# Attention pipeline rescheduled: deeper exp/split buffering, row maximum split into single-bank half-rows, and new step positions for the side work on every engine

A Trainium2 kernel in raw Bass, reviewed for correctness before it was run.

## The reference

~~~python
import numpy as np
import jax
import jax.numpy as jnp
def _softmax(x, axis=-1):
    return jax.nn.softmax(x, axis=axis)
def _gelu(x):
    return jax.nn.gelu(x, approximate=True)
def _silu(x):
    return jax.nn.silu(x)
def _sigmoid(x):
    return jax.nn.sigmoid(x)
def _layernorm(x, axis=-1, eps=1e-5):
    m = jnp.mean(x, axis=axis, keepdims=True)
    v = jnp.var(x, axis=axis, keepdims=True)
    return (x - m) / jnp.sqrt(v + eps)
def _scatter_add(tgt, idx, src, axis=0):
    return tgt.at[idx].add(src)
def _segment_sum(src, seg, n):
    return jax.ops.segment_sum(src, seg, n)
kernel_name = 'mk_conv_seq_d2_conv_nchw512_606141'
def setup_inputs(seed: int = 0):
    np.random.seed(seed)
    _w = jnp.asarray
    def _rec_inputs():
        import jax
        import jax.numpy as jnp
        _gk = jax.random.key(seed)
        x = 7.22e-05 + 1 * jax.random.normal(jax.random.fold_in(_gk, 1), (16, 512, 32, 32), jnp.float32)
        return x
    x = _rec_inputs()
    def _L0_conv_setup():
        import jax, jax.numpy as jnp
        import numpy as np
        N_HEADS = 8
        D_K = 64
        SCALE = D_K ** (-0.5)
        key = jax.random.key(seed)
        k1, k2, k3, k4, k5 = jax.random.split(key, 5)
        C = 512
        inner = N_HEADS * D_K
        return {'x': jax.random.normal(k1, (16, C, 32, 32), dtype=jnp.float32), 'W_qkv': jax.random.normal(k2, (C, 3 * inner), dtype=jnp.float32) * C ** (-0.5), 'b_qkv': jax.random.normal(k3, (3 * inner,), dtype=jnp.float32) * 0.02, 'W_out': jax.random.normal(k4, (inner, C), dtype=jnp.float32) * inner ** (-0.5), 'b_out': jax.random.normal(k5, (C,), dtype=jnp.float32) * 0.02}
    _L0_conv_all = _L0_conv_setup()
    _L0_conv_in = {k: v for k, v in _L0_conv_all.items() if k in ('W_qkv', 'b_qkv', 'W_out', 'b_out', )}
    del _L0_conv_all
    def _L1_conv_setup():
        import jax, jax.numpy as jnp
        import numpy as np
        BN_EPS = 1e-05
        def relu6(v):
            return jnp.clip(v, 0.0, 6.0)
        key = jax.random.key(seed)
        ks = jax.random.split(key, 7)
        C, R = (512, 128)
        B, H, W = (8, 128, 128)
        x = jax.random.normal(ks[0], (B, C, H, W), dtype=jnp.float32)
        w_guide = jax.random.normal(ks[1], (R, C), dtype=jnp.float32) * (1.0 / np.sqrt(C))
        w_fuse = jax.random.normal(ks[2], (C, R), dtype=jnp.float32) * (1.0 / np.sqrt(R))
        bn_gamma = jax.random.normal(ks[3], (C,), dtype=jnp.float32) * 0.1 + 1.0
        bn_beta = jax.random.normal(ks[4], (C,), dtype=jnp.float32) * 0.1
        bn_mean = jax.random.normal(ks[5], (C,), dtype=jnp.float32) * 0.1
        bn_var = jax.random.uniform(ks[6], (C,), dtype=jnp.float32, minval=0.5, maxval=1.5)
        return {'x': x, 'w_guide': w_guide, 'w_fuse': w_fuse, 'bn_gamma': bn_gamma, 'bn_beta': bn_beta, 'bn_mean': bn_mean, 'bn_var': bn_var}
    _L1_conv_all = _L1_conv_setup()
    _L1_conv_in = {k: v for k, v in _L1_conv_all.items() if k in ('w_guide', 'w_fuse', 'bn_gamma', 'bn_beta', 'bn_mean', 'bn_var', )}
    del _L1_conv_all
    return {
        "x": x,
        "L0_conv_W_qkv": _L0_conv_in["W_qkv"],
        "L0_conv_b_qkv": _L0_conv_in["b_qkv"],
        "L0_conv_W_out": _L0_conv_in["W_out"],
        "L0_conv_b_out": _L0_conv_in["b_out"],
        "L1_conv_w_guide": _L1_conv_in["w_guide"],
        "L1_conv_w_fuse": _L1_conv_in["w_fuse"],
        "L1_conv_bn_gamma": _L1_conv_in["bn_gamma"],
        "L1_conv_bn_beta": _L1_conv_in["bn_beta"],
        "L1_conv_bn_mean": _L1_conv_in["bn_mean"],
        "L1_conv_bn_var": _L1_conv_in["bn_var"],
    }
def reference(x, L0_conv_W_qkv, L0_conv_b_qkv, L0_conv_W_out, L0_conv_b_out, L1_conv_w_guide, L1_conv_w_fuse, L1_conv_bn_gamma, L1_conv_bn_beta, L1_conv_bn_mean, L1_conv_bn_var):
    import jax
    import jax.numpy as jnp
    def _L0_conv_ref(x, W_qkv, b_qkv, W_out, b_out):
        import jax, jax.numpy as jnp
        import numpy as np
        N_HEADS = 8
        D_K = 64
        SCALE = D_K ** (-0.5)
        B, C, H, W = x.shape
        N = H * W
        xt = x.reshape(B, C, N).transpose(0, 2, 1)
        qkv = (xt @ W_qkv + b_qkv).reshape(B, N, N_HEADS, 3 * D_K)
        q, k, v = jnp.split(qkv, 3, axis=-1)
        attn = jnp.einsum('bihd,bjhd->bhij', q, k) * SCALE
        attn = jax.nn.softmax(attn, axis=-1)
        res = jnp.einsum('bhij,bjhd->bihd', attn, v).reshape(B, N, N_HEADS * D_K)
        res = res @ W_out + b_out + xt
        return res.transpose(0, 2, 1).reshape(B, C, H, W)
    def _L1_conv_ref(x, w_guide, w_fuse, bn_gamma, bn_beta, bn_mean, bn_var):
        import jax, jax.numpy as jnp
        import numpy as np
        BN_EPS = 1e-05
        def relu6(v):
            return jnp.clip(v, 0.0, 6.0)
        y = jnp.mean(x, axis=(2, 3))
        y = relu6(jnp.einsum('rc,bc->br', w_guide, y))
        y = jnp.einsum('cr,br->bc', w_fuse, y)
        inv_std = jax.lax.rsqrt(bn_var + BN_EPS)
        y = relu6((y - bn_mean) * inv_std * bn_gamma + bn_beta)
        return x + y[:, :, None, None]
    def _gn(v, G=32, eps=1e-5):
        B_, C_, H_, W_ = v.shape
        g = v.reshape(B_, G, C_ // G, H_, W_)
        m = jnp.mean(g, axis=(2, 3, 4), keepdims=True)
        s = jnp.var(g, axis=(2, 3, 4), keepdims=True)
        return ((g - m) / jnp.sqrt(s + eps)).reshape(v.shape)
    def _ln_c(v, eps=1e-6):
        m = jnp.mean(v, axis=1, keepdims=True)
        s = jnp.var(v, axis=1, keepdims=True)
        return (v - m) / jnp.sqrt(s + eps)
    def _ln_t(v, eps=1e-5):
        m = jnp.mean(v, axis=-1, keepdims=True)
        s = jnp.var(v, axis=-1, keepdims=True)
        return (v - m) / jnp.sqrt(s + eps)
    def _to_tokens(v):
        B_, C_, H_, W_ = v.shape
        return v.reshape(B_, C_, H_ * W_).transpose(0, 2, 1)
    def _from_tokens(t, like):
        B_, C_, H_, W_ = like.shape
        return t.transpose(0, 2, 1).reshape(B_, C_, H_, W_)
    x = _L0_conv_ref(x, L0_conv_W_qkv, L0_conv_b_qkv, L0_conv_W_out, L0_conv_b_out)
    x = _L1_conv_ref(x, L1_conv_w_guide, L1_conv_w_fuse, L1_conv_bn_gamma, L1_conv_bn_beta, L1_conv_bn_mean, L1_conv_bn_var)
    return x
_drawn_inputs = setup_inputs
def setup_inputs(seed=0):
    import zlib
    import numpy as np
    out = dict(_drawn_inputs(seed))
    spreads = {}
    factors = {'L1_conv_bn_gamma': 7.99, 'L1_conv_bn_var': 4.537}
    for name, (base, spread) in spreads.items():
        noise = np.random.default_rng([zlib.crc32(name.encode()), seed]).standard_normal(out[name].shape)
        drawn = base * np.exp(spread * noise) if base else spread * noise
        out[name] = jnp.asarray(drawn.astype(out[name].dtype))
    for name, factor in factors.items():
        out[name] = (out[name] * factor).astype(out[name].dtype)
    return out
~~~

## The kernel before

This version passed the check below.

Parts that the change does not touch are left out, as marked.

~~~python
from contextlib import ExitStack
import concourse.bass as bass
from concourse import mybir
P = 128
F32 = mybir.dt.float32
F32R = mybir.dt.float32r
ALU = mybir.AluOpType
ACT = mybir.ActivationFunctionType
AX_X = mybir.AxisListType.X
BATCH, C, TOK = 16, 512, 1024
HEADS, DK, RED = 8, 64, 128
CK = C // P
HALF = TOK // 2
KT = TOK // P
PAIRS = HEADS // 2
UNITS = 2 * KT
STEPS = HEADS * UNITS
QKV = 3 * DK
VW = DK + 1
LAG = 2
SCORE_BANKS, HI_BUFS, LO_BUFS, RAW_BUFS = 3, 3, 2, 2
SCALE = DK ** -0.5
BN_EPS = 1e-5
QK_AT = {0: 0, 3: 1}
MAX_AT = {6: 0, 7: 1, 8: 2, 9: 3, 11: 4, 12: 5, 13: 6, 14: 7}
SHIFT1_AT, SHIFT0_AT = 1, 11
OUT_AT = {4: (0, 0), 5: (0, 1), 6: (0, 2), 7: (0, 3), 12: (1, 0), 13: (1, 1), 14: (1, 2), 15: (1, 3)}
POOL_LO = (7, 9, 12, 14)
DEN_AT, RCP_AT, NORM_AT, RES_AT = (10, 2), (12, 4), (15, 7), (0, 8)
X_AT = {6: (5, 8, 11, 14), 7: (1, 4, 7, 10)}
SEAM = [("qk", 0), ("v", 0), ("qk", 1), ("v", 1), ("out", 0, 0), ("v", 2), ("out", 0, 1), ("max", 0),
        ("v", 3), ("out", 0, 2), ("out", 0, 3), ("max", 1), ("v", 4), ("out", 1, 0), ("max", 2),
        ("out", 1, 1), ("v", 5), ("out", 1, 2), ("max", 3), ("out", 1, 3), ("v", 6), ("max", 4),
        ("gate1",), ("v", 7), ("max", 5), ("gate2",), ("max", 6), ("shift",), ("max", 7)]
def seam(ends, begins):
    return [i for i in SEAM if (ends if i[0] in ("out", "gate1", "gate2") else begins)]
def beside(h, u):
    items = []
    if u in QK_AT and h + 1 < HEADS:
        items.append(("qk", h + 1, QK_AT[u]))
    if u == SHIFT1_AT:
        items.append(("shift", h, 1))
    if u in OUT_AT and h % 2 == 0 and h > 0:
        items.append(("out", h // 2 - 1, *OUT_AT[u]))
    if u in MAX_AT and h + 1 < HEADS:
        items.append(("max", h + 1, MAX_AT[u]))
    if u == SHIFT0_AT and h + 1 < HEADS:
        items.append(("shift", h + 1, 0))
    return items
def lo_done(g):
    pool = g % UNITS in POOL_LO
    return pool, sum((i % UNITS in POOL_LO) == pool for i in range(g + 1))
LO_POOL = HEADS * len(POOL_LO)
LO_DVE = STEPS - LO_POOL
def attention_block_kernel(nc, x, w_qkv, b_qkv, w_out, b_out, w_guide, w_fuse, gamma, beta, mean, var, out):
    x_v = x.rearrange("b (k p) h w -> b p k (h w)", p=P)
    out_v = out.rearrange("b (k p) h w -> b p k (h w)", p=P)
    wq_v = w_qkv.rearrange("(k p) n -> p k n", p=P)
    with ExitStack() as ctx:
        def sb(name, shape, dt=F32):
            return ctx.enter_context(nc.sbuf_tensor(name, shape, dt))
        def sem(name):
            return ctx.enter_context(nc.semaphore(name))
# ... lines 64 to 72 left out
        q_both = sb("q_both", [P, 2, TOK], F32R)
        k_twice = sb("k_twice", [P, 2, TOK], F32R)
        k_low = sb("k_low", [P, 2, TOK], F32R)
        q_shift = sb("q_shift", [P, 2, HALF], F32R)
        p_raw = sb("p_raw", [P, RAW_BUFS, HALF])
        p_hi = sb("p_hi", [P, HI_BUFS, HALF], F32R)
        p_lo = sb("p_lo", [P, LO_BUFS, HALF], F32R)
        acc = sb("acc", [P, CK, TOK])
        res_hi = sb("res_hi", [P, TOK], F32R)
        res_lo = sb("res_lo", [P, TOK], F32R)
        den_rows = sb("den_rows", [32, HALF])
        res = sb("res", [P, 2, HALF])
        den_sp = sb("den_sp", [P, HALF // P])
        rcp_sp = sb("rcp_sp", [P, HALF // P])
        top = sb("top", [P, 2, KT])
        top_row = sb("top_row", [4, 2, P], F32R)
        ident = sb("ident", [P, P])
        guide_t = sb("guide_t", [P, CK, RED])
        fuse_t = sb("fuse_t", [P, C])
        b_qk = sb("b_qk", [P, HEADS])
        b_v = sb("b_v", [P, PAIRS])
        b_res = sb("b_res", [P, CK])
        bn = sb("bn", [P, 4, CK])
        bn_scale = sb("bn_scale", [P, CK])
        bn_shift = sb("bn_shift", [P, CK])
        tmp = sb("tmp", [P, 4, CK])
        sums = sb("sums", [P, CK, 2])
# ... lines 100 to 102 left out
        rcp_dram = nc.dram_tensor("rcp_dram", [2, HALF], F32, kind="Internal").ap()
        ps_s = ctx.enter_context(nc.psum_tensor("ps_s", [P, SCORE_BANKS, HALF], F32))
        ps_o = ctx.enter_context(nc.psum_tensor("ps_o", [P, 2, HALF], F32))
        ps_m = ctx.enter_context(nc.psum_tensor("ps_m", [P, 2, HALF], F32))
        ps_p = ctx.enter_context(nc.psum_tensor("ps_p", [P, HALF], F32))
# ... lines 108 to 131 left out
        gate2_ps = sem("gate2_ps")
        qk_hi_done = sem("qk_hi_done")
        v_hi_done = sem("v_hi_done")
        top_row_done = sem("top_row_done")
        p_hi_done = sem("p_hi_done")
        p_raw_done = sem("p_raw_done")
        den_done = sem("den_done")
        res_hi_done = sem("res_hi_done")
        y_done = sem("y_done")
        qk_lo_done = sem("qk_lo_done")
        v_lo_done = sem("v_lo_done")
        max_done = sem("max_done")
        p_lo_dve = sem("p_lo_dve")
        rcp_done = sem("rcp_done")
        norm_done = sem("norm_done")
        out_done = sem("out_done")
        avg_done = sem("avg_done")
        y1_done = sem("y1_done")
        y2_done = sem("y2_done")
        gate_chain = sem("gate_chain")
        p_lo_pool = sem("p_lo_pool")
        res_lo_done = sem("res_lo_done")
        shift_in = [sem("shift_in0"), sem("shift_in1")]
        den_spread = sem("den_spread")
        rcp_out = sem("rcp_out")
        rcp_in = sem("rcp_in")
        stored = sem("stored")
        half_cols = [slice(0, HALF), slice(HALF, TOK)]
        def rows(h):
            return slice(DK * (h % 2), DK * (h % 2) + DK)
        def last(n, m=1):
            return lambda b, i: b * (n * m) + (i + 1) * m
        n_qk = n_shift = n_head_half = last(2 * HEADS)
        n_pair_half = last(2 * PAIRS)
        n_v = last(KT)
        n_max = last(HEADS * KT)
        n_step = last(STEPS)
        n_out = last(PAIRS * 2 * CK)
        n_one = last(1)
        n_x = last(2 * CK)
        n_x_dma = last(2 * CK, 16)
        n_shift_dma = last(HEADS, 32)
        n_head_half_dma = last(2 * HEADS, 16)
        out_i = lambda p, half, m: (p * 2 + half) * CK + m
        block = ctx.enter_context(nc.Block())
        @block.sync
        def _(sp):
            flat = acc[:].rearrange("p k n -> p (k n)")
            def load_first_x(j):
                if j:
                    sp.wait_ge(x_lo_done, j)
                sp.dma_start(x_raw[:, :], x_v[0][:, j // 2, half_cols[j % 2]]).then_inc(x_loaded, 16)
            for part in range(2):
                if part:
# ... lines 186 to 189 left out
                if part == 0:
                    sp.dma_start(bn[:, 0, :], gamma.rearrange("(k p) -> p k", p=P),
                                 allow_slow_non_contiguous=True).then_inc(vec_loaded, 16)
                    sp.dma_start(bn[:, 1, :], beta.rearrange("(k p) -> p k", p=P),
                                 allow_slow_non_contiguous=True).then_inc(vec_loaded, 16)
                    sp.dma_start(bn[:, 2, :], mean.rearrange("(k p) -> p k", p=P),
                                 allow_slow_non_contiguous=True).then_inc(vec_loaded, 16)
                    sp.dma_start(bn[:, 3, :], var.rearrange("(k p) -> p k", p=P),
                                 allow_slow_non_contiguous=True).then_inc(vec_loaded, 16)
                    sp.dma_start(tmp[:, 3, :], b_out.rearrange("(k p) -> p k", p=P),
                                 allow_slow_non_contiguous=True).then_inc(vec_loaded, 16)
                    sp.dma_start(b_qk[:, :], b_qkv.rearrange("(h j) -> j h", j=QKV)[0:P, :],
                                 allow_slow_non_contiguous=True).then_inc(vec_loaded, 16)
                    by_pair = b_qkv.rearrange("(q t j) -> t j q", t=2, j=QKV)
                    for t in range(2):
                        sp.dma_start(b_v[rows(t), :], by_pair[t, P:QKV, :],
                                 allow_slow_non_contiguous=True).then_inc(vec_loaded, 16)
            sp.wait_ge(w_lo_done, 2)
            sp.dma_start(flat[:, 0:PAIRS * C].rearrange("p (q n) -> p q n", q=PAIRS),
                         w_out.rearrange("(q p) n -> p q n", p=P)).then_inc(w_loaded, 16)
            sp.dma_start(flat[:, 2048:2560], w_guide).then_inc(w_loaded, 16)
            sp.dma_start(flat[:, 2560:3072].rearrange("p (k r) -> p k r", k=CK),
                         w_fuse.rearrange("(k p) r -> p k r", p=P)).then_inc(w_loaded, 16)
            def load_x(b, j):
                sp.wait_ge(x_lo_done, n_x(b, j - 1) if j else n_x(b - 1, 2 * CK - 1))
                sp.dma_start(x_raw[:, :], x_v[b][:, j // 2, half_cols[j % 2]]).then_inc(x_loaded, 16)
            def shift_operand(b, h, half):
                sp.wait_ge(top_row_done, n_shift(b, 2 * h + half))
                sp.dma_start(q_shift[0:DK, half, :].bitcast(F32),
                             q_both[0:DK, h % 2, half_cols[half]].bitcast(F32)).then_inc(shift_in[half], 16)
                sp.dma_start(q_shift[DK:DK + 1, half, :].bitcast(F32),
                             top_row[:, half, :].bitcast(F32)).then_inc(shift_in[half], 16)
# ... lines 222 to 232 left out
            def attention(b, has_next):
                chunk = 0
                for h in range(HEADS):
                    for u in range(UNITS):
                        for item in beside(h, u):
                            if item[0] == "shift":
                                shift_operand(b, item[1], item[2])
                        if u == DEN_AT[0]:
                            spread_den(b, h, 0)
                        if u == DEN_AT[1] and h:
                            spread_den(b, h - 1, 1)
                        if u == RCP_AT[0]:
                            spread_rcp(b, h, 0)
                        if u == RCP_AT[1] and h:
                            spread_rcp(b, h - 1, 1)
                        if has_next and h in X_AT and u + 2 in X_AT[h]:
                            load_x(b + 1, chunk)
                            chunk += 1
                        if has_next and h == HEADS - 2 and u == UNITS - 1:
                            load_x(b + 1, chunk)
                            chunk += 1
            def end(b, has_next, items):
                spread_den(b, HEADS - 1, 1)
                spread_rcp(b, HEADS - 1, 1)
                for item in items:
                    if item[0] == "shift":
                        shift_operand(b + 1, 0, 0)
                for m in range(CK):
                    sp.wait_ge(y_done, b * CK + m + 1)
                    sp.dma_start(out_v[b][:, m, :], acc[:, m, :]).then_inc(stored, 16)
                sp.wait_ge(stored, b * (CK * 16) + CK * 16)
# ... lines 264 to 278 left out
        def _(pool):
            nc.gpsimd.memset(ident[:, :], 0.0).then_inc(consts_done, 1)
            nc.gpsimd.memset(v_hi[:, :, :].bitcast(F32), 1.0).then_inc(consts_done, 1)
            nc.gpsimd.memset(v_lo[:, :, :].bitcast(F32), 0.0).then_inc(consts_done, 1)
            pool.wait_ge(consts_done, 3)
            nc.gpsimd.memset(k_low[DK:P, :, :].bitcast(F32), 1.0).then_inc(consts_done, 1)
            pool.wait_ge(consts_done, 4)
            nc.gpsimd.affine_select(out=ident[:, :], in_=ident[:, :], compare_op=ALU.not_equal, fill=1.0,
                                    base=0, pattern=[[-1, P]], channel_multiplier=1).then_inc(consts_done, 1)
            def split_x(b, j):
                pool.wait_ge(x_hi_done, n_x(b, j))
                cols = (slice(None), j // 2, half_cols[j % 2])
                nc.gpsimd.tensor_tensor(out=x_lo[cols], in0=x_raw[:, :], in1=x_hi[cols].bitcast(F32),
                                        op=ALU.subtract).then_inc(x_lo_done, 1)
            def split_res(b, p, half):
                pool.wait_ge(res_hi_done, n_pair_half(b, 2 * p + half))
                nc.gpsimd.tensor_tensor(out=res_lo[:, half_cols[half]], in0=res[:, half, :],
                                        in1=res_hi[:, half_cols[half]].bitcast(F32),
                                        op=ALU.subtract).then_inc(res_lo_done, 1)
            def attention(b, has_next):
                chunk = 0
                for g in range(STEPS):
                    h, u = divmod(g, UNITS)
                    if lo_done(g)[0]:
                        pool.wait_ge(p_raw_done, n_step(b, g))
                        pool.wait_ge(pv_ps, n_step(b, g - LO_BUFS))
                        nc.gpsimd.tensor_tensor(out=p_lo[:, g % LO_BUFS, :], in0=p_raw[:, g % RAW_BUFS, :],
                                                in1=p_hi[:, g % HI_BUFS, :].bitcast(F32),
                                                op=ALU.subtract).then_inc(p_lo_pool, 1)
                    if h and h % 2 == 0 and u in RES_AT:
                        split_res(b, h // 2 - 1, RES_AT.index(u))
                    if has_next and h in X_AT and u in X_AT[h]:
                        split_x(b + 1, chunk)
                        chunk += 1
            def end(b):
                split_res(b, PAIRS - 1, 0)
                split_res(b, PAIRS - 1, 1)
            for j in range(2 * CK):
# ... lines 317 to 323 left out
        def _(act):
# ... lines 325 to 327 left out
            def split_x(b, j):
                act.wait_ge(x_loaded, n_x_dma(b, j))
                nc.scalar.activation(x_hi[:, j // 2, half_cols[j % 2]], x_raw[:, :],
                                     ACT.Copy).then_inc(x_hi_done, 1)
            def qk(b, h, half):
                act.wait_ge(qk_ps, n_qk(b, 2 * h + half))
                cols = (h % 2, half_cols[half])
                nc.scalar.activation(q_both[(slice(0, DK), *cols)], ps_p[0:DK, :], ACT.Identity,
# ... lines 336 to 340 left out
            def v(b, kt):
                act.wait_ge(v_ps, n_v(b, kt))
                nc.scalar.activation(v_hi[:, kt, :].rearrange("p (h j) -> p h j", j=VW)[:, :, 0:DK],
                                     ps_s[:, kt % SCORE_BANKS, :].rearrange("p (h j) -> p h j", j=DK),
                                     ACT.Copy).then_inc(v_hi_done, 1)
            def shift(b, h, half):
                act.wait_ge(shift_ps, n_shift(b, 2 * h + half))
                if h:
# ... lines 349 to 351 left out
            def den(b, h, half):
                i = 2 * h + half
                act.wait_ge(pv_ps, n_step(b, h * UNITS + half * KT + KT - 1))
                if i:
                    act.wait_ge(den_spread, n_head_half_dma(b, i - 1))
                at = DK if h % 2 == 0 else DK - 32
                nc.scalar.activation(den_rows[:, :], ps_o[at:at + 32, half, :], ACT.Copy).then_inc(den_done, 1)
            def split_res(b, p, half):
# ... lines 360 to 362 left out
                nc.scalar.activation(res_hi[:, half_cols[half]], res[:, half, :],
                                     ACT.Copy).then_inc(res_hi_done, 1)
            def attention(b, has_next):
                chunk = 0
                for g in range(STEPS):
                    h, u = divmod(g, UNITS)
                    act.wait_ge(score_ps, n_step(b, g))
                    if g >= HI_BUFS:
                        act.wait_ge(pv_ps, n_step(b, g - HI_BUFS))
                    nc.scalar.activation(p_hi[:, g % HI_BUFS, :], ps_s[:, g % SCORE_BANKS, :], ACT.Exp,
                                         scale=SCALE).then_inc(p_hi_done, 1)
                    if g >= RAW_BUFS:
# ... lines 375 to 377 left out
                        else:
                            act.wait_ge(p_lo_dve, b * LO_DVE + n)
                    nc.scalar.activation(p_raw[:, g % RAW_BUFS, :], ps_s[:, g % SCORE_BANKS, :], ACT.Exp,
                                         scale=SCALE).then_inc(p_raw_done, 1)
                    for item in beside(h, u):
                        if item[0] == "qk":
# ... lines 384 to 392 left out
                    if has_next and h in X_AT and u in X_AT[h]:
                        if chunk == 0:
                            act.wait_ge(qk_ps, n_qk(b, 2 * HEADS - 1))
                        split_x(b + 1, chunk)
                        chunk += 1
            def between(b, nb, items):
                for item in items:
                    if item[0] == "qk":
# ... lines 401 to 437 left out
        def _(dve):
            flat = acc[:].rearrange("p k n -> p (k n)")
            chained = [0]
            def link(ins):
                chained[0] += 1
                ins.then_inc(set_chain, 1)
                dve.wait_ge(set_chain, chained[0])
            dve.wait_ge(vec_loaded, 16 * 8)
            nc.vector.tensor_scalar(tmp[:, 0, :], bn[:, 3, :], BN_EPS, None, ALU.add).then_inc(std_in, 1)
            dve.wait_ge(std_done, 1)
            link(nc.vector.reciprocal(tmp[:, 2, :], tmp[:, 1, :]))
            link(nc.vector.tensor_tensor(out=tmp[:, 1, :], in0=tmp[:, 2, :], in1=tmp[:, 2, :], op=ALU.mult))
# ... lines 450 to 455 left out
            for part in range(2):
                dve.wait_ge(w_hi_done, part + 1)
                nc.vector.tensor_tensor(out=wqkv_lo[:, 2 * part:2 * part + 2, :].rearrange("p k n -> p (k n)"),
                                        in0=flat[:, 0:2 * 3 * C],
                                        in1=wqkv_hi[:, 2 * part:2 * part + 2, :].rearrange("p k n -> p (k n)").bitcast(F32),
                                        op=ALU.subtract).then_inc(w_lo_done, 1)
            dve.wait_ge(w_hi_done, 3)
            nc.vector.tensor_tensor(out=wout_lo[:, :, :].rearrange("p q n -> p (q n)"), in0=flat[:, 0:PAIRS * C],
                                    in1=wout_hi[:, :, :].rearrange("p q n -> p (q n)").bitcast(F32),
                                    op=ALU.subtract).then_inc(w_lo_done, 1)
            dve.wait_ge(tr_ps, 2)
            nc.vector.tensor_copy(guide_t[:, :, :].rearrange("p k r -> p (k r)"), ps_m[:, 0, :]).then_inc(tr_done, 1)
            nc.vector.tensor_copy(fuse_t[:, :], ps_m[:, 1, :]).then_inc(tr_done, 1)
            dve.wait_ge(b_ps, 1)
            nc.vector.tensor_tensor(out=b_res[:, :], in0=ps_p[:, 0:CK], in1=tmp[:, 3, :],
                                    op=ALU.add).then_inc(b_done, 1)
            def qk(b, h, half):
                dve.wait_ge(qk_hi_done, n_qk(b, 2 * h + half))
                cols = (h % 2, half_cols[half])
                nc.vector.scalar_tensor_tensor(out=q_both[(slice(DK, P), *cols)], in0=ps_p[0:DK, :],
                                               scalar=b_qk[0:DK, h:h + 1],
                                               in1=q_both[(slice(0, DK), *cols)].bitcast(F32),
                                               op0=ALU.add, op1=ALU.subtract)
                nc.vector.scalar_tensor_tensor(out=k_low[(slice(0, DK), *cols)], in0=ps_p[DK:P, :],
                                               scalar=b_qk[DK:P, h:h + 1],
                                               in1=k_twice[(slice(DK, P), *cols)].bitcast(F32),
                                               op0=ALU.add, op1=ALU.subtract).then_inc(qk_lo_done, 1)
            def v(b, kt):
                dve.wait_ge(v_hi_done, n_v(b, kt))
                cols = [t[:, kt, :].rearrange("p (h j) -> p h j", j=VW)[:, :, 0:DK] for t in (v_lo, v_hi)]
                nc.vector.tensor_tensor(out=cols[0],
                                        in0=ps_s[:, kt % SCORE_BANKS, :].rearrange("p (h j) -> p h j", j=DK),
                                        in1=cols[1].bitcast(F32), op=ALU.subtract).then_inc(v_lo_done, 1)
            def row_max(b, h, qt):
                dve.wait_ge(max_ps, n_max(b, h * KT + qt))
                nc.vector.tensor_reduce(out=top[:, h % 2, qt:qt + 1], in_=ps_m[:, :, :].rearrange("p a n -> p (a n)"),
                                        op=ALU.max, axis=AX_X).then_inc(max_done, 1)
            def out_add(b, p, half, m):
                i = out_i(p, half, m)
                dve.wait_ge(out_ps, n_out(b, i))
                if p == 0:
                    dve.wait_ge(acc_loaded, b * 16 + 16)
                else:
                    dve.wait_ge(out_done, n_out(b, i - 2 * CK))
                to = acc[:, m, half_cols[half]]
                if p < PAIRS - 1:
                    nc.vector.tensor_tensor(out=to, in0=ps_p[:, :], in1=to, op=ALU.add).then_inc(out_done, 1)
                else:
                    nc.vector.scalar_tensor_tensor(out=to, in0=ps_p[:, :], scalar=1.0, in1=to, op0=ALU.mult,
                                                   op1=ALU.add, accum_out=sums[:, m, half:half + 1]).then_inc(out_done, 1)
            def reciprocal(b, h, half):
                dve.wait_ge(den_spread, n_head_half_dma(b, 2 * h + half))
                nc.vector.reciprocal(rcp_sp[:, :], den_sp[:, :]).then_inc(rcp_done, 1)
            def normalise(b, h, half):
                dve.wait_ge(rcp_in, n_head_half_dma(b, 2 * h + half))
                nc.vector.tensor_tensor(out=res[rows(h), half, :], in0=ps_o[rows(h), half, :],
                                        in1=res[rows(h), half, :], op=ALU.mult).then_inc(norm_done, 1)
            def attention(b):
                for g in range(STEPS):
                    h, u = divmod(g, UNITS)
                    by_pool, n = lo_done(g)
                    if not by_pool:
                        dve.wait_ge(p_raw_done, n_step(b, g))
                        if g >= LO_BUFS:
                            dve.wait_ge(pv_ps, n_step(b, g - LO_BUFS))
                        nc.vector.tensor_tensor(out=p_lo[:, g % LO_BUFS, :], in0=p_raw[:, g % RAW_BUFS, :],
                                                in1=p_hi[:, g % HI_BUFS, :].bitcast(F32),
                                                op=ALU.subtract).then_inc(p_lo_dve, 1)
                    for item in beside(h, u):
                        if item[0] == "qk":
                            qk(b, item[1], item[2])
                        if item[0] == "max":
                            row_max(b, item[1], item[2])
                        if item[0] == "out":
                            out_add(b, *item[1:])
                    if u == RCP_AT[0]:
                        reciprocal(b, h, 0)
                    if u == RCP_AT[1] and h:
                        reciprocal(b, h - 1, 1)
                    if u == NORM_AT[0]:
                        normalise(b, h, 0)
                    if u == NORM_AT[1] and h:
                        normalise(b, h - 1, 1)
            gate_links = 5
            def between(b, nb, items):
                links = [0]
                def chain(ins):
                    links[0] += 1
                    ins.then_inc(gate_chain, 1)
                    dve.wait_ge(gate_chain, b * gate_links + links[0])
                for item in items:
                    if item[0] == "qk":
                        qk(nb, 0, item[1])
                    if item[0] == "v":
                        v(nb, item[1])
                    if item[0] == "max":
                        row_max(nb, 0, item[1])
                    if item == ("out", 0, 1):
                        reciprocal(b, HEADS - 1, 1)
                    if item == ("out", 1, 0):
                        normalise(b, HEADS - 1, 1)
                    if item[0] == "out":
                        out_add(b, PAIRS - 1, item[1], item[2])
                    if item == ("out", 1, CK - 1):
                        dve.wait_ge(out_done, n_out(b, out_i(PAIRS - 1, 1, CK - 1)))
                        chain(nc.vector.tensor_tensor(out=y2[:, 0, :], in0=sums[:, :, 0], in1=sums[:, :, 1], op=ALU.add))
                        nc.vector.scalar_tensor_tensor(out=avg[:, :], in0=y2[:, 0, :], scalar=1.0 / TOK, in1=b_res[:, :],
                                                       op0=ALU.mult, op1=ALU.add).then_inc(avg_done, 1)
                    if item[0] == "gate1":
                        dve.wait_ge(gate1_ps, n_one(b, 0))
                        nc.vector.tensor_scalar(y1[:, :], ps_p[:, 0:1], 0.0, 6.0, ALU.max, ALU.min).then_inc(y1_done, 1)
                    if item[0] == "gate2":
                        dve.wait_ge(gate2_ps, n_one(b, 0))
                        chain(nc.vector.tensor_tensor(out=y2[:, 1, :], in0=ps_p[:, 0:CK], in1=bn_scale[:, :], op=ALU.mult))
                        chain(nc.vector.tensor_tensor(out=y2[:, 2, :], in0=y2[:, 1, :], in1=bn_shift[:, :], op=ALU.add))
                        chain(nc.vector.tensor_scalar(y2[:, 1, :], y2[:, 2, :], 0.0, 6.0, ALU.max, ALU.min))
                        chain(nc.vector.tensor_tensor(out=y2[:, 2, :], in0=y2[:, 1, :], in1=b_res[:, :], op=ALU.add))
                        nc.vector.tensor_copy(y2[:, 3, :], y2[:, 2, :]).then_inc(y2_done, 1)
            dve.wait_ge(consts_done, 4)
            between(0, 0, seam(False, True))
            with dve.Fori(0, BATCH - 1) as b:
# ... lines 577 to 581 left out
        def _(pe):
            flat = acc[:].rearrange("p k n -> p (k n)")
            mm = nc.tensor.matmul
            pe.wait_ge(consts_done, 5)
            pe.wait_ge(w_loaded, 16 * 5)
            pe.wait_ge(vec_loaded, 16 * 8)
            for k in range(CK):
                done = nc.tensor.transpose(ps_m[:, 0, k * P:(k + 1) * P], flat[:, 2048 + k * P:2048 + (k + 1) * P], ident[:, :])
            done.then_inc(tr_ps, 1)
            for k in range(CK):
                done = nc.tensor.transpose(ps_m[:, 1, k * P:(k + 1) * P], flat[:, 2560 + k * P:2560 + (k + 1) * P], ident[:, :])
            done.then_inc(tr_ps, 1)
            for m in range(CK):
                for q in range(PAIRS):
                    done = mm(ps_p[:, m:m + 1], flat[:, q * C + m * P:q * C + (m + 1) * P], b_v[:, q:q + 1],
                              start=(q == 0), stop=(q == PAIRS - 1))
            done.then_inc(b_ps, 1)
            def split3(to, pairs):
                n = 3 * len(pairs)
# ... lines 601 to 605 left out
                return done
            def qk(b, h, half, free):
                free()
                if h == 0:
                    pe.wait_ge(x_lo_done, n_x(b, 2 * CK - 1))
                w, t = slice(h * QKV, h * QKV + P), half_cols[half]
                split3(ps_p[:, :], [(wqkv_hi[:, k, w], wqkv_lo[:, k, w], x_hi[:, k, t], x_lo[:, k, t])
                                    for k in range(CK)]).then_inc(qk_ps, 1)
            def v(b, kt):
                if kt >= SCORE_BANKS:
                    pe.wait_ge(v_lo_done, n_v(b, kt - SCORE_BANKS))
                t = slice(kt * P, (kt + 1) * P)
                w_v = [w[:, :, :].rearrange("p k (h j) -> p k h j", j=QKV)[:, :, :, P:QKV] for w in (wqkv_hi, wqkv_lo)]
                split3(ps_s[:, kt % SCORE_BANKS, :], [(x_hi[:, k, t], x_lo[:, k, t], w_v[0][:, k], w_v[1][:, k])
                                                      for k in range(CK)]).then_inc(v_ps, 1)
            def row_max(b, h, qt):
                if qt == 0:
                    pe.wait_ge(qk_lo_done, n_qk(b, 2 * h + 1))
                if qt or h:
                    pe.wait_ge(max_done, n_max(b, h * KT + qt - 1))
                for kh in range(2):
                    done = mm(ps_m[:, kh, :], q_both[:, h % 2, qt * P:(qt + 1) * P],
                              k_twice[:, h % 2, half_cols[kh]], start=True, stop=True)
                done.then_inc(max_ps, 1)
            def shift(b, h, half, free):
                free()
                pe.wait_ge(max_done, n_max(b, h * KT + 4 * half + 3))
                nc.tensor.transpose(ps_p[0:4, 0:P], top[:, h % 2, 4 * half:4 * half + 4],
                                    ident[:, :]).then_inc(shift_ps, 1)
            def out_proj(b, p, half, m, free):
                free()
                pe.wait_ge(res_lo_done, n_pair_half(b, 2 * p + half))
                w, t = slice(m * P, (m + 1) * P), half_cols[half]
                split3(ps_p[:, :], [(wout_hi[:, p, w], wout_lo[:, p, w], res_hi[:, t], res_lo[:, t])]).then_inc(out_ps, 1)
            def scores(b, g):
                h, u = divmod(g, UNITS)
                half, kt = divmod(u, KT)
                if g >= SCORE_BANKS:
                    pe.wait_ge(p_raw_done, n_step(b, g - SCORE_BANKS))
                else:
                    pe.wait_ge(v_lo_done, n_v(b, KT - 1))
                if kt == 0:
                    pe.wait_ge(shift_in[half], n_shift_dma(b, h))
                keys = slice(kt * P, (kt + 1) * P)
                to = ps_s[:, g % SCORE_BANKS, :]
                mm(to, k_twice[:, h % 2, keys], q_both[:, h % 2, half_cols[half]], start=True, stop=False)
                mm(to, k_low[0:DK + 1, h % 2, keys], q_shift[0:DK + 1, half, :],
                   start=False, stop=True).then_inc(score_ps, 1)
            def values(b, g):
                h, u = divmod(g, UNITS)
                half, kt = divmod(u, KT)
                if kt == 0 and h:
                    pe.wait_ge(norm_done, n_head_half(b, 2 * (h - 1) + half))
                at = h * VW if h % 2 == 0 else h * VW - DK
                cols = slice(at, at + P)
                to = ps_o[:, half, :]
                pe.wait_ge(p_hi_done, n_step(b, g))
                mm(to, v_hi[:, kt, cols], p_hi[:, g % HI_BUFS, :], start=(kt == 0), stop=False)
                mm(to, v_lo[:, kt, cols], p_hi[:, g % HI_BUFS, :], start=False, stop=False)
                by_pool, n = lo_done(g)
                if by_pool:
                    pe.wait_ge(p_lo_pool, b * LO_POOL + n)
                else:
                    pe.wait_ge(p_lo_dve, b * LO_DVE + n)
                mm(to, v_hi[:, kt, cols], p_lo[:, g % LO_BUFS, :], start=False, stop=(kt == KT - 1)).then_inc(pv_ps, 1)
            reader = [None]
            def free():
                if reader[0]:
                    pe.wait_ge(*reader[0])
            def shared(item, b):
                kind = item[0]
# ... lines 677 to 685 left out
            def attention(b):
                reader[0] = (top_row_done, n_shift(b, 0))
                for g in range(STEPS + LAG):
# ... lines 689 to 692 left out
                    if g < STEPS:
                        for item in beside(*divmod(g, UNITS)):
                            if item[0] == "max":
                                row_max(b, item[1], item[2])
                            else:
                                shared(item, b)
            def between(b, nb, items):
                for item in items:
                    if item[0] == "qk":
# ... lines 702 to 710 left out
                    if item[0] == "gate1":
                        free()
                        pe.wait_ge(avg_done, n_one(b, 0))
                        for k in range(CK):
                            done = mm(ps_p[:, 0:1], guide_t[:, k, :], avg[:, k:k + 1], start=(k == 0), stop=(k == CK - 1))
                        done.then_inc(gate1_ps, 1)
                        reader[0] = (y1_done, n_one(b, 0))
                    if item[0] == "gate2":
                        free()
                        for m in range(CK):
                            done = mm(ps_p[:, m:m + 1], fuse_t[:, m * P:(m + 1) * P], y1[:, :], start=True, stop=True)
                        done.then_inc(gate2_ps, 1)
                        reader[0] = (y2_done, n_one(b, 0))
            pe.wait_ge(w_lo_done, 3)
            pe.wait_ge(tr_done, 2)
            reader[0] = (b_done, 1)
            between(0, 0, seam(False, True))
# ... lines 728 to 732 left out
_INS = ["x", "L0_conv_W_qkv", "L0_conv_b_qkv", "L0_conv_W_out", "L0_conv_b_out", "L1_conv_w_guide", "L1_conv_w_fuse",
        "L1_conv_bn_gamma", "L1_conv_bn_beta", "L1_conv_bn_mean", "L1_conv_bn_var"]
_OUTS = [((16, 512, 32, 32), "float32")]
def kernel(**inputs):
# ... lines 737 to 742 left out
    for name in _INS:
        a = _np.ascontiguousarray(inputs[name])
        arrays[f"in_{name}_dram"] = a
        args.append(nc.dram_tensor(f"in_{name}_dram", a.shape, _mybir.dt.from_np(a.dtype), kind="ExternalInput").ap())
    for i, (shape, dtype) in enumerate(_OUTS):
        dt = _mybir.dt.from_np(_np.dtype(dtype))
        args.append(nc.dram_tensor(f"out_{i}_dram", shape, dt, kind="ExternalOutput").ap())
# ... lines 750 to 753 left out
~~~

## The change

The change deepens the software pipeline between scores and values: `LAG` goes to 3, with four `p_hi` and three `p_lo` and `p_raw` buffers. The row maximum is cut into sixteen one-bank pieces per head, which alternate between the two banks of `ps_m`. TensorE can then fill one bank while VectorE reduces the other, and a small second reduction joins the two key halves into `top`. VectorE takes each low-part subtraction one step later, and the projection, shift, output, denominator and normalise slots move to match.

~~~diff
--- before.py
+++ after.py
@@ -16,23 +16,25 @@
 UNITS = 2 * KT
 STEPS = HEADS * UNITS
 QKV = 3 * DK
 VW = DK + 1
-LAG = 2
-SCORE_BANKS, HI_BUFS, LO_BUFS, RAW_BUFS = 3, 3, 2, 2
+LAG = 3
+SCORE_BANKS, HI_BUFS, LO_BUFS, RAW_BUFS = 3, 4, 3, 3
 SCALE = DK ** -0.5
 BN_EPS = 1e-5
 QK_AT = {0: 0, 3: 1}
-MAX_AT = {6: 0, 7: 1, 8: 2, 9: 3, 11: 4, 12: 5, 13: 6, 14: 7}
-SHIFT1_AT, SHIFT0_AT = 1, 11
-OUT_AT = {4: (0, 0), 5: (0, 1), 6: (0, 2), 7: (0, 3), 12: (1, 0), 13: (1, 1), 14: (1, 2), 15: (1, 3)}
-POOL_LO = (7, 9, 12, 14)
-DEN_AT, RCP_AT, NORM_AT, RES_AT = (10, 2), (12, 4), (15, 7), (0, 8)
+MAX_ORDER = [(4 * half + qt, kh) for half in range(2) for kh in range(2) for qt in range(4)]
+MAX_FROM = 3
+MAX_LATE = MAX_FROM + len(MAX_ORDER) - UNITS
+SHIFT1_AT, SHIFT0_AT = 4, 12
+OUT_AT = {6: (0, 0), 7: (0, 1), 8: (0, 2), 9: (0, 3), 12: (1, 0), 13: (1, 1), 14: (1, 2), 15: (1, 3)}
+POOL_LO = (4, 7, 10, 13)
+DEN_AT, RCP_AT, NORM_AT, RES_AT = (11, 3), (13, 5), (0, 8), (1, 9)
 X_AT = {6: (5, 8, 11, 14), 7: (1, 4, 7, 10)}
-SEAM = [("qk", 0), ("v", 0), ("qk", 1), ("v", 1), ("out", 0, 0), ("v", 2), ("out", 0, 1), ("max", 0),
-        ("v", 3), ("out", 0, 2), ("out", 0, 3), ("max", 1), ("v", 4), ("out", 1, 0), ("max", 2),
-        ("out", 1, 1), ("v", 5), ("out", 1, 2), ("max", 3), ("out", 1, 3), ("v", 6), ("max", 4),
-        ("gate1",), ("v", 7), ("max", 5), ("gate2",), ("max", 6), ("shift",), ("max", 7)]
+SEAM = [("qk", 0), ("v", 0), ("qk", 1), ("v", 1), ("out", 0, 0), ("v", 2), ("max", 0), ("out", 0, 1), ("max", 1),
+        ("v", 3), ("max", 2), ("out", 0, 2), ("max", 3), ("out", 0, 3), ("v", 4), ("max", 4), ("max", 5),
+        ("out", 1, 0), ("v", 5), ("max", 6), ("out", 1, 1), ("max", 7), ("out", 1, 2), ("v", 6), ("out", 1, 3),
+        ("max", 8), ("max", 9), ("gate1",), ("max", 10), ("max", 11), ("gate2",), ("shift",), ("v", 7), ("max", 12)]
 def seam(ends, begins):
     return [i for i in SEAM if (ends if i[0] in ("out", "gate1", "gate2") else begins)]
 def beside(h, u):
     items = []
@@ -41,10 +43,12 @@
     if u == SHIFT1_AT:
         items.append(("shift", h, 1))
     if u in OUT_AT and h % 2 == 0 and h > 0:
         items.append(("out", h // 2 - 1, *OUT_AT[u]))
-    if u in MAX_AT and h + 1 < HEADS:
-        items.append(("max", h + 1, MAX_AT[u]))
+    if u < MAX_LATE:
+        items.append(("max", h, u + UNITS - MAX_FROM))
+    if u >= MAX_FROM and h + 1 < HEADS:
+        items.append(("max", h + 1, u - MAX_FROM))
     if u == SHIFT0_AT and h + 1 < HEADS:
         items.append(("shift", h + 1, 0))
     return items
 def lo_done(g):
@@ -83,8 +87,9 @@
         den_rows = sb("den_rows", [32, HALF])
         res = sb("res", [P, 2, HALF])
         den_sp = sb("den_sp", [P, HALF // P])
         rcp_sp = sb("rcp_sp", [P, HALF // P])
+        top_half = sb("top_half", [P, 2, KT, 2])
         top = sb("top", [P, 2, KT])
         top_row = sb("top_row", [4, 2, P], F32R)
         ident = sb("ident", [P, P])
         guide_t = sb("guide_t", [P, CK, RED])
@@ -140,8 +145,9 @@
         y_done = sem("y_done")
         qk_lo_done = sem("qk_lo_done")
         v_lo_done = sem("v_lo_done")
         max_done = sem("max_done")
+        top_done = sem("top_done")
         p_lo_dve = sem("p_lo_dve")
         rcp_done = sem("rcp_done")
         norm_done = sem("norm_done")
         out_done = sem("out_done")
@@ -163,9 +169,10 @@
             return lambda b, i: b * (n * m) + (i + 1) * m
         n_qk = n_shift = n_head_half = last(2 * HEADS)
         n_pair_half = last(2 * PAIRS)
         n_v = last(KT)
-        n_max = last(HEADS * KT)
+        n_max = last(HEADS * 2 * KT)
+        n_top = last(2 * HEADS)
         n_step = last(STEPS)
         n_out = last(PAIRS * 2 * CK)
         n_one = last(1)
         n_x = last(2 * CK)
@@ -244,12 +251,9 @@
                         if u == RCP_AT[0]:
                             spread_rcp(b, h, 0)
                         if u == RCP_AT[1] and h:
                             spread_rcp(b, h - 1, 1)
-                        if has_next and h in X_AT and u + 2 in X_AT[h]:
-                            load_x(b + 1, chunk)
-                            chunk += 1
-                        if has_next and h == HEADS - 2 and u == UNITS - 1:
+                        if has_next and (h + (u + 2) // UNITS) in X_AT and (u + 2) % UNITS in X_AT[h + (u + 2) // UNITS]:
                             load_x(b + 1, chunk)
                             chunk += 1
             def end(b, has_next, items):
                 spread_den(b, HEADS - 1, 1)
@@ -300,9 +304,10 @@
                 for g in range(STEPS):
                     h, u = divmod(g, UNITS)
                     if lo_done(g)[0]:
                         pool.wait_ge(p_raw_done, n_step(b, g))
-                        pool.wait_ge(pv_ps, n_step(b, g - LO_BUFS))
+                        if g >= LO_BUFS:
+                            pool.wait_ge(pv_ps, n_step(b, g - LO_BUFS))
                         nc.gpsimd.tensor_tensor(out=p_lo[:, g % LO_BUFS, :], in0=p_raw[:, g % RAW_BUFS, :],
                                                 in1=p_hi[:, g % HI_BUFS, :].bitcast(F32),
                                                 op=ALU.subtract).then_inc(p_lo_pool, 1)
                     if h and h % 2 == 0 and u in RES_AT:
@@ -485,12 +490,19 @@
                 cols = [t[:, kt, :].rearrange("p (h j) -> p h j", j=VW)[:, :, 0:DK] for t in (v_lo, v_hi)]
                 nc.vector.tensor_tensor(out=cols[0],
                                         in0=ps_s[:, kt % SCORE_BANKS, :].rearrange("p (h j) -> p h j", j=DK),
                                         in1=cols[1].bitcast(F32), op=ALU.subtract).then_inc(v_lo_done, 1)
-            def row_max(b, h, qt):
-                dve.wait_ge(max_ps, n_max(b, h * KT + qt))
-                nc.vector.tensor_reduce(out=top[:, h % 2, qt:qt + 1], in_=ps_m[:, :, :].rearrange("p a n -> p (a n)"),
+            def row_max(b, h, i):
+                qt, kh = MAX_ORDER[i]
+                dve.wait_ge(max_ps, n_max(b, h * 2 * KT + i))
+                nc.vector.tensor_reduce(out=top_half[:, h % 2, qt, kh:kh + 1], in_=ps_m[:, i % 2, :],
                                         op=ALU.max, axis=AX_X).then_inc(max_done, 1)
+                if i % KT == KT - 1:
+                    half = i // KT
+                    dve.wait_ge(max_done, n_max(b, h * 2 * KT + i))
+                    nc.vector.tensor_reduce(out=top[:, h % 2, 4 * half:4 * half + 4],
+                                            in_=top_half[:, h % 2, 4 * half:4 * half + 4, :],
+                                            op=ALU.max, axis=AX_X).then_inc(top_done, 1)
             def out_add(b, p, half, m):
                 i = out_i(p, half, m)
                 dve.wait_ge(out_ps, n_out(b, i))
                 if p == 0:
@@ -509,51 +521,55 @@
             def normalise(b, h, half):
                 dve.wait_ge(rcp_in, n_head_half_dma(b, 2 * h + half))
                 nc.vector.tensor_tensor(out=res[rows(h), half, :], in0=ps_o[rows(h), half, :],
                                         in1=res[rows(h), half, :], op=ALU.mult).then_inc(norm_done, 1)
+            def p_low(b, g):
+                by_pool, n = lo_done(g)
+                if not by_pool:
+                    dve.wait_ge(p_raw_done, n_step(b, g))
+                    if g >= LO_BUFS:
+                        dve.wait_ge(pv_ps, n_step(b, g - LO_BUFS))
+                    nc.vector.tensor_tensor(out=p_lo[:, g % LO_BUFS, :], in0=p_raw[:, g % RAW_BUFS, :],
+                                            in1=p_hi[:, g % HI_BUFS, :].bitcast(F32),
+                                            op=ALU.subtract).then_inc(p_lo_dve, 1)
             def attention(b):
                 for g in range(STEPS):
                     h, u = divmod(g, UNITS)
-                    by_pool, n = lo_done(g)
-                    if not by_pool:
-                        dve.wait_ge(p_raw_done, n_step(b, g))
-                        if g >= LO_BUFS:
-                            dve.wait_ge(pv_ps, n_step(b, g - LO_BUFS))
-                        nc.vector.tensor_tensor(out=p_lo[:, g % LO_BUFS, :], in0=p_raw[:, g % RAW_BUFS, :],
-                                                in1=p_hi[:, g % HI_BUFS, :].bitcast(F32),
-                                                op=ALU.subtract).then_inc(p_lo_dve, 1)
+                    if g:
+                        p_low(b, g - 1)
                     for item in beside(h, u):
-                        if item[0] == "qk":
-                            qk(b, item[1], item[2])
                         if item[0] == "max":
                             row_max(b, item[1], item[2])
                         if item[0] == "out":
                             out_add(b, *item[1:])
+                    if u - 1 in QK_AT and h + 1 < HEADS:
+                        qk(b, h + 1, QK_AT[u - 1])
                     if u == RCP_AT[0]:
                         reciprocal(b, h, 0)
                     if u == RCP_AT[1] and h:
                         reciprocal(b, h - 1, 1)
-                    if u == NORM_AT[0]:
-                        normalise(b, h, 0)
-                    if u == NORM_AT[1] and h:
-                        normalise(b, h - 1, 1)
+                    if u in NORM_AT and h:
+                        normalise(b, h - 1, NORM_AT.index(u))
+                p_low(b, STEPS - 1)
             gate_links = 5
             def between(b, nb, items):
                 links = [0]
                 def chain(ins):
                     links[0] += 1
                     ins.then_inc(gate_chain, 1)
                     dve.wait_ge(gate_chain, b * gate_links + links[0])
+                if ("out", 0, 0) in items:
+                    normalise(b, HEADS - 1, 0)
                 for item in items:
                     if item[0] == "qk":
                         qk(nb, 0, item[1])
                     if item[0] == "v":
                         v(nb, item[1])
                     if item[0] == "max":
                         row_max(nb, 0, item[1])
-                    if item == ("out", 0, 1):
+                    if item == ("out", 0, 0):
                         reciprocal(b, HEADS - 1, 1)
-                    if item == ("out", 1, 0):
+                    if item == ("out", 0, 3):
                         normalise(b, HEADS - 1, 1)
                     if item[0] == "out":
                         out_add(b, PAIRS - 1, item[1], item[2])
                     if item == ("out", 1, CK - 1):
@@ -617,20 +633,19 @@
                 t = slice(kt * P, (kt + 1) * P)
                 w_v = [w[:, :, :].rearrange("p k (h j) -> p k h j", j=QKV)[:, :, :, P:QKV] for w in (wqkv_hi, wqkv_lo)]
                 split3(ps_s[:, kt % SCORE_BANKS, :], [(x_hi[:, k, t], x_lo[:, k, t], w_v[0][:, k], w_v[1][:, k])
                                                       for k in range(CK)]).then_inc(v_ps, 1)
-            def row_max(b, h, qt):
-                if qt == 0:
-                    pe.wait_ge(qk_lo_done, n_qk(b, 2 * h + 1))
-                if qt or h:
-                    pe.wait_ge(max_done, n_max(b, h * KT + qt - 1))
-                for kh in range(2):
-                    done = mm(ps_m[:, kh, :], q_both[:, h % 2, qt * P:(qt + 1) * P],
-                              k_twice[:, h % 2, half_cols[kh]], start=True, stop=True)
-                done.then_inc(max_ps, 1)
+            def row_max(b, h, i):
+                qt, kh = MAX_ORDER[i]
+                if i in (0, 4):
+                    pe.wait_ge(qk_lo_done, n_qk(b, 2 * h + i // 4))
+                if h or i >= 2:
+                    pe.wait_ge(max_done, n_max(b, h * 2 * KT + i - 2))
+                mm(ps_m[:, i % 2, :], q_both[:, h % 2, qt * P:(qt + 1) * P],
+                   k_twice[:, h % 2, half_cols[kh]], start=True, stop=True).then_inc(max_ps, 1)
             def shift(b, h, half, free):
                 free()
-                pe.wait_ge(max_done, n_max(b, h * KT + 4 * half + 3))
+                pe.wait_ge(top_done, n_top(b, 2 * h + half))
                 nc.tensor.transpose(ps_p[0:4, 0:P], top[:, h % 2, 4 * half:4 * half + 4],
                                     ident[:, :]).then_inc(shift_ps, 1)
             def out_proj(b, p, half, m, free):
                 free()
~~~

## The check

The check is the build for the chip, then a run in the instruction-level simulator with its race detector on. The run must end, and the outputs must be finite and agree with the reference within bounds. The ways it can end:

A. it passes
B. a data race: two accesses to the same memory (SBUF, PSUM or DRAM) that nothing orders, a PSUM bank conflict among them
C. a semaphore race: a wait that different increments can meet, or an increment or clear that is not ordered with a wait and can change what the wait sees
D. deadlock or hang: instructions wait on each other for ever, whether the build finds the cycle, the simulator stops, or the run times out
E. NaN or inf turns up in an output or on the way
F. wrong values: finite, but they differ from the reference by more than the check allows
G. a read of memory that was never written or still holds another tile's data, or an access out of bounds
H. the build refuses the kernel: no space, an operand or instruction that the hardware rules do not allow, or a check of the builder such as low-precision accumulation
I. the chip stops the program with an error

## The review, before the run

**Cross-engine order in the step loop (least trusted)**

`beside(h, u)` fixes the TensorE order. At `u == 4` it yields `("shift", h, 1)` first, because `SHIFT1_AT` is now 4. It then yields `("max", h + 1, 1)`, because `u >= MAX_FROM`.

TensorE's `shift` starts with `free()`, which waits for the last reader of `ps_p`. The previous `ps_p` user is `("qk", h + 1, 1)` at `u == 3`. Its last reader is the second `scalar_tensor_tensor` in VectorE's `qk`, which increments `qk_lo_done`. The body of `shared` is hidden, but no earlier event would protect `ps_p`.

VectorE no longer runs `qk` inside the item loop. It runs one step later and after the items: `if u - 1 in QK_AT and h + 1 < HEADS: qk(b, h + 1, QK_AT[u - 1])`. At `u == 4` it therefore runs `p_low`, then `row_max(b, h + 1, 1)`, and only then `qk(b, h + 1, 1)`.

Numbers for b=0, h=0, g=4:
- `max_ps`: the seam gives 13 (items 0..12), u=0..2 give 3 more, and `("max", 1, 0)` at u=3 makes 17. VectorE's `row_max(0, 1, 1)` waits for 16+1+1 = 18.
- The 18th increment comes from the TensorE matmul queued behind `shift(0, 0, 1)`.
- `qk_lo_done`: the seam gives 2 and `qk(1, 0)` at VectorE u=1 makes 3. TensorE's `free()` waits for `n_qk(0, 3)` = 4.
- The fourth increment comes from VectorE's `qk(1, 1)`, queued behind that `row_max`.

TensorE waits for VectorE and VectorE waits for TensorE. No other engine increments either semaphore, and both queues are in order. ScalarE, Pool and SP run dry soon after.

The old order was safe: VectorE ran `qk` in the items of its own step, ahead of the maximum. The other deferred slot is safe too. At u=1 TensorE has only `("max", h, 14)`, which needs no `ps_p`, and its next `ps_p` use is at u=3.

**Earlier work, checked for a failure that would come first**
- Seam: each of max 0..12 appears once. Items 0 and 4 wait for the matching half of `qk_lo_done`, and `shift` waits for `top_done`, which follows item 7. `v` waits three banks back. No cycle.
- `ps_m`: item i uses bank `i % 2` and waits for `max_done` of i-2, so the refilled bank has been read. The two banks are distinct. At h=0, i<2 the setup's `tr_done`, or the previous batch's `top_done`, covers it.
- `top_half`: all eight pieces of a half are written before the join. The join waits on VectorE's own `max_done`, which the same-engine read needs. [P,4,2] reduced over X gives [P,4].
- `p_hi`, `p_raw`, `p_lo`: the waits go back by the buffer counts 4, 3 and 3. At a batch change, `den` for the last half waits for `pv_ps` of step 127. TensorE reached that point only after the last low parts.
- `LAG` 3: `scores(g)` needs `p_raw(g-3)` and `values(g-3)` needs `p_lo(g-3)`. VectorE supplies the latter in its step g-2, so there is no cycle.
- `res`: new reciprocals for half 0 at u=13 follow VectorE's `out_add` at u=6..9. That depends on `res_lo_done`, so Pool has finished reading. Half 1 is alike.
- `lo_done` still counts 32 Pool and 96 VectorE pieces per batch.

**Space and PSUM**

The new buffers add about 6.1 KiB per partition. Reconstructing the hidden shapes gives roughly 208.4 KiB before and 214.6 KiB after, within trn2's 224 KiB active size. The old version already exceeded the 208 KiB that the Trainium skill (SBUF — State Buffer) calls usable after the descriptor scratch, so the limit here is evidently higher. PSUM stays at eight banks.

**Numerics**

A maximum of two half-row maxima equals the full-row maximum.

**Conclusion**

The run should stop in the first batch, at step 4 of head 0, with TensorE in `free()` and VectorE in `row_max`.

A 3%, B 2%, C 1%, D 90%, E 0.5%, F 1%, G 0.5%, H 2%, I 0%

Forecast: D.

## The result

The version deadlocked.

~~~text
DeadlockException: Deadlock detected!
simulate(): machine quiescent with 7 timeline(s) still parked — deadlock:
  core 0 I-1078: parked on SemWait { wait: SyncWait { sync_type: semaphore, id: 119, ant_name: Some("shift_ps"), wait_mode: sem_ge_reg, wait_value: None, wait_reg: Some("Activation_tmp_1075") }, receive_overhead_ns: 8 }
  core 0 I-1080: parked on DeviceAcquire { device: Engine { engine: Activation, component: WAIT_STAGE }, role: OTHER, parts: DeviceParts { mask: 65535, mode: 0 } }
  core 0 I-3439: parked on SemWait { wait: SyncWait { sync_type: semaphore, id: 118, ant_name: Some("max_ps"), wait_mode: sem_ge_reg, wait_value: None, wait_reg: Some("DVE_tmp_3436") }, receive_overhead_ns: 7 }
  core 0 I-3441: parked on DeviceAcquire { device: Engine { engine: DVE, component: WAIT_STAGE }, role: OTHER, parts: DeviceParts { mask: 65535, mode: 0 } }
  core 0 I-5711: parked on SemWait { wait: SyncWait { sync_type: semaphore, id: 133, ant_name: Some("qk_lo_done"), wait_mode: sem_ge_reg, wait_value: None, wait_reg: Some("PE_tmp_5707") }, receive_overhead_ns: 12 }
  core 0 I-616: parked on SemWait { wait: SyncWait { sync_type: semaphore, id: 129, ant_name: Some("p_raw_done"), wait_mode: sem_ge_reg, wait_value: None, wait_reg: Some("Pool_tmp_613") }, receive_overhead_ns: 8 }
  core 0 I-99: parked on SemWait { wait: SyncWait { sync_type: semaphore, id: 127, ant_name: Some("top_row_done"), wait_mode: sem_ge_reg, wait_value: None, wait_reg: Some("SP_tmp_96") }, receive_overhead_ns: 0 }
  Core 0: PE waits for DVE, DVE waits for PE.
  The program has branches, so an instruction said to be still to come may never run.
  Core 0: PE is stuck at I-5711 (RegisterAlu, just before kernel.py:648): qk_lo_done (Sem133) is 3 and must be >= 4. DVE I-3412 (TensorScalarPtr, kernel.py:484) adds 1 on each pass of its loop, and DVE is stuck in that loop at I-3439; 29 more instructions would add to it.
  Core 0: DVE is stuck at I-3439 (TensorReduce, kernel.py:497): max_ps (Sem118) is 17 and must be >= 18. PE I-5646 (Matmult, kernel.py:643) adds 1 on each pass of its loop, and PE is stuck in that loop at I-5711; 242 more instructions would add to it.
  Core 0: PL is stuck at I-616 (EventSemaphore, just before kernel.py:310): p_raw_done (Sem129) is 5 and must be >= 8. ACT I-1031 (Activation, kernel.py:385) adds 1 on each pass of its loop, and ACT is stuck in that loop at I-1078; 255 more instructions would add to it.
[cut]
~~~

## The repair

A later version passed the same check. Against the failing version:

~~~diff
--- before.py
+++ after.py
@@ -530,25 +530,25 @@
                         dve.wait_ge(pv_ps, n_step(b, g - LO_BUFS))
                     nc.vector.tensor_tensor(out=p_lo[:, g % LO_BUFS, :], in0=p_raw[:, g % RAW_BUFS, :],
                                             in1=p_hi[:, g % HI_BUFS, :].bitcast(F32),
                                             op=ALU.subtract).then_inc(p_lo_dve, 1)
             def attention(b):
                 for g in range(STEPS):
                     h, u = divmod(g, UNITS)
                     if g:
                         p_low(b, g - 1)
+                    if u - 1 in QK_AT and h + 1 < HEADS:
+                        qk(b, h + 1, QK_AT[u - 1])
                     for item in beside(h, u):
                         if item[0] == "max":
                             row_max(b, item[1], item[2])
                         if item[0] == "out":
                             out_add(b, *item[1:])
-                    if u - 1 in QK_AT and h + 1 < HEADS:
-                        qk(b, h + 1, QK_AT[u - 1])
                     if u == RCP_AT[0]:
                         reciprocal(b, h, 0)
                     if u == RCP_AT[1] and h:
                         reciprocal(b, h - 1, 1)
                     if u in NORM_AT and h:
                         normalise(b, h - 1, NORM_AT.index(u))
                 p_low(b, STEPS - 1)
             gate_links = 5
             def between(b, nb, items):
~~~

## Which parts matter

Each of these was run through the same check:

- only the part of the repair at lines 539 to 539 (from `for item in beside(h, u):`) of the failing version: failed with a data race ("RaceCondition: Single-core race (core 0) / WRITE(q_both) without proper synchronization with prior op WRITE(q_both) which is DVE instruction #44, but this WRITE is only synchronized with DVE instructions through #41. / Prior Instruction I-3407 : DVE TensorScalarPtr wait:S[qk_hi_done]>=R[DVE_tmp_3404] out=[dt.float32r@q_both_set+132096:[[2048, 64], [1, 512]]] in=[dt.float32@ps_p_set:[[512, 64], [1, 512]], dt.float32@b_qk_set+1:[[8, 64], [1, 1]], dt.float32@q_both_set+1024:[[2048, 64], [1, 512]]] op0=AluOpType.add reverse0=False op1=AluOpType.subtract reve")
- only the part of the repair at lines 544 to 545 (from `if u - 1 in QK_AT and h + 1 < HEADS:`) of the failing version: deadlocked, as before

## Why

**The fault.** Two changed pieces disagree about the order of step 4. `SHIFT1_AT, SHIFT0_AT = 4, 12` and `MAX_FROM = 3` make `beside(0, 4)` return `("shift", 0, 1)` and then `("max", 1, 1)`. In the failing version VectorE runs `qk(b, h + 1, QK_AT[u - 1])` one step late and after the item loop, so its step 4 runs `row_max(0, 1, 1)` and then `qk(0, 1, 1)`.

In code order, with b=0 and h=0:
- TensorE: `shift` comes first, with `free()` at its head. The matmul of `("max", 1, 1)` comes behind it.
- VectorE: `row_max(0, 1, 1)` with its wait on `max_ps` comes first. `qk(0, 1, 1)` comes behind it.

TensorE waits in `free()` for the reader of `ps_p`. Its last user was the projection issued at u=3, so the target is `n_qk(0, 3)` = 4. The seam gave `qk_lo_done` 2 and VectorE's step 1 gave 1 more, which makes 3. The fourth increment belongs to VectorE's `qk(0, 1, 1)`.

VectorE waits for `n_max(0, 16 + 1)` = 18. The seam gave `max_ps` 13, steps 0 to 2 gave 3, and `("max", 1, 0)` at u=3 gave 1, which makes 17. The eighteenth is the matmul behind `shift`.

The tool prints exactly these numbers: "qk_lo_done (Sem133) is 3 and must be >= 4" and "max_ps (Sem118) is 17 and must be >= 18". Its summary is "PE waits for DVE, DVE waits for PE." TensorE's stop, "just before kernel.py:648", is just ahead of the transpose in `shift`.

The other engines are victims. ScalarE is parked on `shift_ps`, which `shift` would increment, and SP on `top_row_done`. Pool sees `p_raw_done` at 5 and needs 8 for its piece at u=7.

**The repair.** It moves the two `qk` lines from behind the item loop to in front of it. VectorE then frees `ps_p` at step 4 before it waits for the maximum. `qk` itself waits only for `qk_hi_done`, which follows the projection TensorE issued at u=3, ahead of `shift`. The cycle is gone, so this is a cure and not a silenced check.

**The runs of parts.** Both halves of the move are needed.
- The insertion alone runs each `qk` twice. The race detector then objects to a second write of `q_both`. The prior write uses `b_qk_set+1`, and its output offset 132096 = 64·2048 + 1024 is partition 64, slot 1, half 0. That is head 1, half 0, whose doubled call stands at u=1. This points to a stop before step 4, so the run does not test the insertion against the deadlock.
- The deletion alone leaves no deferred `qk` in `attention`, so `qk_lo_done` cannot pass 2 in the first batch. It deadlocked. No trace is printed; by the code TensorE would stop earlier, at u=3.

**Not to blame.** `LAG`, the buffer counts, the split maximum, `top_done`, the new seam and the other moved slots stand unchanged in the version that passed. The deferral by a step stays as well; only its place within the step moved. The slot at u=1 did not stall, since `qk_lo_done` reached 3.

**Not settled.** The body of `shared` is left out, so the choice of `qk_lo_done` as the reader rests on the tool's report. Listing the maximum before the shift in `beside` should also break this cycle: not run.

## On a chip

It would hang on a chip too: the two waits form a cycle in the program, and no timing lets either engine reach the increment the other needs. This rests on the code and on the Trainium skill (Trainium Architecture — The Big Picture), which says that each engine runs its own instruction stream and synchronises only through semaphores; no chip run is shown.

## The review in hindsight

The review was right in letter, place and numbers. The deciding step was to lay the two queues side by side at `u == 4` and count: it predicted `max_ps` at 17 against 18 and `qk_lo_done` at 3 against 4, and the tool printed both. It also inferred the hidden reader of `ps_p` from the rule that no earlier event would protect the bank, and the stop on `qk_lo_done` "just before kernel.py:648" bears that out. It rightly cleared the other deferred slot at u=1.

Two smaller flaws remain. The space figures ("roughly 208.4 KiB before and 214.6 KiB after") rest on shapes in lines that are left out, so only the growth of about 6.1 KiB can be checked from the code. The changed `load_x` condition on SP was not discussed at all; the repaired version keeps it and passed.

## What to carry to other kernels

When work is deferred on one engine, recheck its place among the waits inside the new step, not only the step number. For each step, write both engines' queues in order: if the deferred work releases a buffer that the other engine waits for, it must stand ahead of any wait for something the other engine issues after that point. Counting each semaphore up to the first such step can show such a cycle before any run, as it did here. When a call is moved, the insertion and the deletion belong together: here one half alone gave a data race and the other a deadlock.
